# A change to a kernel

A Trainium2 kernel in raw Bass. Each change is traced through the code before it is run; then its result is given, and at the end why.

## The inputs

From the reference program:

~~~python
kernel_name = 'mk_gnn_preln_d2_gnn_r64_4d40ad'
~~~

The reference program's inputs, by name, type and shape:

~~~text
x: float32 [100000, 64]
src: int32 [25000]
dst: int32 [25000]
edge_attr_8: float32 [25000, 8]
L0_gnn_Wq: float32 [64, 64]
L0_gnn_Wk: float32 [64, 64]
L0_gnn_Wv: float32 [64, 64]
L1_gnn_W1l: float32 [64, 128]
L1_gnn_b1: float32 [128]
L1_gnn_W1r: float32 [64, 128]
L1_gnn_W2l: float32 [128, 64]
L1_gnn_b2: float32 [64]
L1_gnn_W2r: float32 [128, 64]
~~~

## The kernel

This version passes the check below.

~~~python
import concourse.bass as bass
from concourse import mybir
from contextlib import ExitStack
N, E, D, HEADS, HID = 100000, 25000, 64, 4, 128
HD = D // HEADS
P = 128
COLS = -(-E // P)
TILES = 4
ROUNDS = COLS // TILES
W = D + HEADS
PAD_KEY = N + TILES * P
TABLE = -(-(PAD_KEY + 1) // (ROUNDS * P // 4)) * (ROUNDS * P // 4)
ROWS = 16
CHUNK = P * ROWS
FULL = N // CHUNK
TAIL = (N - FULL * CHUNK) // ROWS
NB = 4
LEAD = 3
PEEL = 5
EPS = 1e-5
assert COLS == ROUNDS * TILES and FULL + 1 == ROUNDS and FULL * CHUNK + TAIL * ROWS == N
assert (ROUNDS - PEEL) % NB == 0 and TABLE * W % (ROUNDS * P) == 0
ZW = TABLE * W // (ROUNDS * P)
class Chain:
    def __init__(self, eng, sem):
        self.eng, self.sem, self.n, self.g = eng, sem, 0, None
    def link(self, ins):
        self.wait(self.mark(ins))
    def mark(self, ins):
        ins.then_inc(self.sem, 1)
        self.n += 1
        return self.n
    def wait(self, n):
        self.eng.wait_ge(self.sem, n if self.g is None else self.g + n)
def rounds(eng, body, chain=None, first=0):
    start = chain.n - first if chain else 0
    for i in range(PEEL):
        body(i, i, 0)
    per = (chain.n - start) // PEEL if chain else 0
    with eng.Fori(0, (ROUNDS - PEEL) // NB) as g:
        for k in range(PEEL, PEEL + NB):
            if chain:
                chain.g, chain.n = g * (per * NB), start + per * k
            body(g * NB + k, k, g)
            if chain:
                assert chain.n == start + per * (k + 1)
    if chain:
        chain.g, chain.n = None, start + per * ROUNDS
def gnn_kernel(nc, x, src, dst, Wq, Wk, Wv, W1l, b1, W1r, W2l, b2, W2r, out):
    fp32, bf16, i32 = mybir.dt.float32, mybir.dt.bfloat16, mybir.dt.int32
    ALU, ACT, AX = mybir.AluOpType, mybir.ActivationFunctionType, mybir.AxisListType
    V, A, T = nc.vector, nc.scalar, nc.tensor
    ctx = ExitStack()
    with ctx:
        def sb(name, shape, dt=fp32):
            return ctx.enter_context(nc.sbuf_tensor(name, shape, dt))
        def pb(name, shape, dt=fp32):
            return ctx.enter_context(nc.psum_tensor(name, shape, dt))
        def sem(name):
            return ctx.enter_context(nc.semaphore(name))
        def two(make, name, *shape):
            return [make(f"{name}{n}", *shape) for n in range(2)]
        def ring(make, name, *shape):
            return [make(f"{name}{n}", *shape) for n in range(NB)]
        att_sums = nc.dram_tensor("att_sums", [TABLE, W], fp32).ap()
        agg_sums = nc.dram_tensor("agg_sums", [TABLE, W], fp32).ap()
        x1_dram = nc.dram_tensor("x1_dram", [N, D], fp32).ap()
        ident = sb("ident", [P, P])
        upto = sb("upto", [P, TILES * P])
        work = sb("work", [P, ZW])
        zeros = work[:, :]
        mid = work[:, 0:ROWS * D].rearrange("p (r d) -> p r d", d=D)
        eps = sb("eps", [P, 1])
        wqkv = sb("wqkv", [P, 3 * D])
        w1 = sb("w1", [P, HID])
        w2l = sb("w2l", [P, D])
        w2r = sb("w2r", [P, D])
        b1c = sb("b1c", [P, 1])
        b2f = sb("b2f", [3, D])
        b2part = sb("b2part", [3, 3, D], bf16)
        b2rest = sb("b2rest", [3, 2, D])
        b2sel = sb("b2sel", [3, D])
        b2rows = sb("b2rows", [3, 8, D], bf16)
        ones3 = sb("ones3", [3, P], bf16)
        src_key = sb("src_key", [P, ROUNDS, TILES], i32)
        dst_key = sb("dst_key", [P, ROUNDS, TILES], i32)
        spare = sb("spare", [P, ROUNDS, TILES], i32)
        both_keys = sb("both_keys", [P, ROUNDS + LEAD, 2 * TILES], i32)
        x_rows = sb("x_rows", [P, ROUNDS + LEAD, 2 * TILES], i32)
        keys_f = sb("keys_f", [P, 2 * ROUNDS + 1, 2 * TILES])
        dst_row = sb("dst_row", [P, ROUNDS, TILES], i32)
        edge = sb("edge", [P, COLS, D])
        agg = sb("agg", [P, COLS, D])
        inv_dst = sb("inv_dst", [P, ROUNDS, TILES])
        key_col = two(sb, "key_col", [P, 2 * TILES])
        key_row = two(sb, "key_row", [P, TILES * P])
        same = two(sb, "same", [P, TILES, TILES * P])
        count = sb("count", [P, TILES])
        pushed = sb("pushed", [P, TILES])
        sums = ring(sb, "sums", [P, TILES, W])
        sums_out = [s[:].rearrange("p t w -> p (t w)")[:, 0:TILES * D].rearrange("p (t d) -> p t d", d=D) for s in sums]
        sum_row = ring(sb, "sum_row", [P, TILES], i32)
        stats = sb("stats", [P, ROWS, 6])
        mean2 = sb("mean2", [P, ROWS])
        diff = sb("diff", [P, ROWS])
        ssq = sb("ssq", [P, ROWS])
        ssq2 = sb("ssq2", [P, ROWS])
        logv = sb("logv", [P, ROWS])
        rstd = sb("rstd", [P, ROWS])
        rows_x = ring(sb, "rows_x", [P, 2 * TILES], i32)
        rows_att = ring(sb, "rows_att", [P, TILES], i32)
        rows_agg = ring(sb, "rows_agg", [P, 2 * TILES], i32)
        agg_got = ring(sb, "agg_got", [P, 2 * TILES, W])
        x_pair = [t[:].rearrange("p j w -> p (j w)")[:, 0:TILES * 2 * D].rearrange("p (j e d) -> p j e d", e=2, d=D) for t in agg_got]
        att_got = [t[:, 0:TILES, :] for t in agg_got]
        catT = two(sb, "catT", [P, 4 * P])
        gT = two(sb, "gT", [P, 4 * P])
        h_mid, h_pair = (t[:].rearrange("p (j e d) -> p j e d", e=2, d=D) for t in gT)
        hT = catT[0]
        q_sb = sb("q_sb", [P, TILES, D])
        qk = sb("qk", [P, TILES, D])
        att = sb("att", [P, TILES, HEADS])
        att_c = sb("att_c", [P, TILES, HEADS])
        vals = two(sb, "vals", [P, TILES, W])
        z_inv = sb("z_inv", [P, TILES, HEADS])
        x1_e = sb("x1_e", [P, TILES, D])
        h_e = two(sb, "h_e", [P, TILES, W])
        inv_e = sb("inv_e", [P, 2 * TILES])
        msg = [t[:].rearrange("p t w -> p (t w)")[:, 0:TILES * D].rearrange("p (t d) -> p t d", d=D) for t in vals]
        xb = [sb(f"xb{n}", [P, ROWS, D]) for n in range(NB)]
        tb = [sb(f"tb{n}", [P, ROWS, W]) for n in range(NB)]
        cat_e = [t[:].rearrange("p r w -> p (r w)")[:, 0:TILES * 2 * D].rearrange("p (j e d) -> p j e d", e=2, d=D) for t in tb[0:2]]
        zn = sb("zn", [P, ROWS, HEADS])
        cat = [same[n][:].rearrange("p j (r e d) -> p (j r) e d", e=2, d=D) for n in range(2)]
        inv_n = sb("inv_n", [P, ROWS])
        bank = pb("bank", [P, 8, 512])
        KEYS, HT, SUMS = bank[:, 0, :], bank[:, 1, :], [bank[:, 4, :], bank[:, 5, :]]
        QKV = bank[:, 2:4, 0:6 * D].rearrange("p a (t w) -> p a t w", t=2)
        CATT, G, Y = bank[:, 2:4, :], [bank[:, 1, :], bank[:, 6, :]], [bank[:, 7, :], bank[:, 5, :]]
        MSG = [bank[:, 6, :], bank[:, 7, :]]
        s_w, s_keys = sem("weights_in"), sem("edges_in")
        s_fill, s_mask, s_ones = sem("filled"), sem("masks_made"), sem("constants_set")
        s_plain = sem("masks_filled")
        s_z0, s_z1, s_zo = sem("att_sums_zeroed"), sem("agg_sums_zeroed"), sem("spare_rows_zeroed")
        s_ready = sem("keys_ready")
        s_b2 = sem("b2_ready")
        v_step, a_step = sem("vector_step"), sem("scalar_step")
        key_staged, keys_T, key_rows = sem("key_staged"), sem("keys_transposed"), sem("key_rows_copied")
        same_done, sum_done = sem("same_done"), sem("sum_done")
        sums_ready, row_ready = sem("sums_ready"), sem("sum_row_ready")
        scattered = sem("scattered")
        waits_met = sem("waits_met")
        rx_ready, ra_ready, rg_ready = sem("rows_x_ready"), sem("rows_att_ready"), sem("rows_agg_ready")
        got_x, got_att, got_agg = ring(sem, "got_x"), ring(sem, "got_att"), ring(sem, "got_agg")
        ssq_ready, rstd_ready = sem("ssq_ready"), sem("rstd_ready")
        h_ready, hT_done, hT_copied = sem("h_ready"), sem("hT_done"), sem("hT_copied")
        qkv_done, q_copied, att_ready, exp_ready = sem("qkv_done"), sem("q_copied"), sem("att_ready"), sem("exp_ready")
        vals_ready, kept_x, kept_h = sem("vals_ready"), sem("kept_x"), sem("kept_h")
        he_ready = sem("h_edge_ready")
        loaded = [sem(f"chunk_loaded{n}") for n in range(NB)]
        stored = [sem(f"chunk_stored{n}") for n in range(NB)]
        x1_ready = sem("x1_ready")
        cat_ready, cat_e_agg, cat_e_h = sem("cat_ready"), sem("cat_e_agg_ready"), sem("cat_e_h_ready")
        catT_done, catT_copied, g_done, g_ready = sem("catT_done"), sem("catT_copied"), sem("g_done"), sem("g_ready")
        w2_done = sem("w2_done")
        y_read, msg_ready, agg_kept = sem("y_read"), sem("messages_ready"), sem("agg_kept")
        msgT_done, msgT_copied = sem("edge_catT_done"), sem("edge_catT_copied")
        eg_done, eg_ready, w2l_done = sem("edge_g_done"), sem("edge_g_ready"), sem("w2l_done")
        def chunk_of(t, width):
            return t[0:FULL * CHUNK, :].rearrange("(c p r) w -> c p (r w)", p=P, r=ROWS), \
                t[FULL * CHUNK:N, :].rearrange("(p r) w -> p (r w)", r=ROWS)
        x_c, x_t = chunk_of(x, D)
        att_c_, att_t = chunk_of(att_sums, W)
        agg_c, agg_t = chunk_of(agg_sums, W)
        x1_c, x1_t = chunk_of(x1_dram, D)
        out_c, out_t = chunk_of(out, D)
        def bcast(col, inner):
            return col.unsqueeze(len(col.shape)).broadcast_to([*col.shape, inner])
        block = ctx.enter_context(nc.Block())
        @block.sync
        def _(sp):
            last = E - (P - 1) * COLS
            for key, given in ((src_key, src), (dst_key, dst)):
                flat = key[:].rearrange("p a b -> p (a b)")
                if key is src_key:
                    sp.wait_ge(s_fill, 2)
                sp.dma_start(flat[0:P - 1, :], given[0:(P - 1) * COLS].rearrange("(p c) -> p c", c=COLS)).then_inc(s_keys, 16)
                sp.dma_start(flat[P - 1:P, 0:last], given[(P - 1) * COLS:E].rearrange("(p c) -> p c", p=1)).then_inc(s_keys, 16)
            sp.wait_ge(s_fill, 3)
            for to, of in ((wqkv[0:D, 0:D], Wq), (wqkv[D:P, D:2 * D], Wk), (wqkv[D:P, 2 * D:3 * D], Wv),
                           (w1[0:D, :], W1l), (w1[D:P, :], W1r), (w2l[:, :], W2l), (w2r[:, :], W2r),
                           (b1c[:, :], b1.rearrange("(p a) -> p a", a=1)),
                           (b2f[:, :], b2.rearrange("(a n) -> a n", a=1).broadcast_to([3, D]))):
                sp.dma_start(to, of).then_inc(s_w, 16)
            sp.wait_ge(s_fill, 4)
            att_flat, agg_flat = (t.rearrange("n w -> (n w)").rearrange("(c p f) -> c p f", c=ROUNDS, p=P)
                                  for t in (att_sums, agg_sums))
            with sp.Fori(0, ROUNDS) as c:
                sp.dma_start(att_flat[c], zeros).then_inc(s_z0, 16)
            with sp.Fori(0, ROUNDS - LEAD) as c:
                sp.wait_ge(h_ready, c + 1)
                sp.dma_start(agg_flat[c], zeros).then_inc(s_z1, 16)
            for c in range(ROUNDS - LEAD, ROUNDS):
                sp.dma_start(agg_flat[c], zeros).then_inc(s_z1, 16)
            sp.dma_start(out[N:TABLE, :].rearrange("(p r) w -> p (r w)", p=P), zeros[:, 0:(TABLE - N) * D // P]).then_inc(s_zo, 16)
            def load(k, c, whole, x_from, t_from):
                n = k % NB
                if whole:
                    sp.dma_start(xb[n][:].rearrange("p r w -> p (r w)"), x_from[0][c - 1]).then_inc(loaded[n], 16)
                    sp.dma_start(tb[n][:].rearrange("p r w -> p (r w)"), t_from[0][c - 1]).then_inc(loaded[n], 16)
                else:
                    sp.dma_start(xb[n][0:TAIL].rearrange("p r w -> p (r w)"), x_from[1]).then_inc(loaded[n], 16)
                    sp.dma_start(tb[n][0:TAIL].rearrange("p r w -> p (r w)"), t_from[1]).then_inc(loaded[n], 16)
            def stream(x_from, t_from, to, ready, per, before):
                load(0, 0, False, x_from, t_from)
                for i in range(1, NB - 1):
                    load(i, i, True, x_from, t_from)
                def body(i, k, g):
                    n = k % NB
                    if k + NB - 1 < ROUNDS:
                        if k:
                            sp.wait_ge(stored[(k - 1) % NB], (g + (k - 1) // NB + 1) * 16 + before[(k - 1) % NB])
                        load(k + NB - 1, i + NB - 1, True, x_from, t_from)
                    sp.wait_ge(ready, (i + 1) * per)
                    sp.dma_start(to[0][i - 1] if k else to[1], xb[n][0:P if k else TAIL].rearrange("p r w -> p (r w)")).then_inc(stored[n], 16)
                for i in range(PEEL):
                    body(i, i, 0)
                with sp.Fori(0, (ROUNDS - PEEL) // NB - 1) as g:
                    for k in range(PEEL, PEEL + NB):
                        body(g * NB + k, k, g)
                for i in range(ROUNDS - NB, ROUNDS):
                    body(i, i, 0)
            uses = [16 * len(range(n, ROUNDS, NB)) for n in range(NB)]
            sp.wait_ge(scattered, 64 * ROUNDS)
            stream((x_c, x_t), (att_c_, att_t), (x1_c, x1_t), x1_ready, 1, [0] * NB)
            for n in range(NB):
                sp.wait_ge(stored[n], uses[n])
            sp.wait_ge(scattered, 2 * 64 * ROUNDS)
            stream((x1_c, x1_t), (agg_c, agg_t), (out_c, out_t), y_read, 2, uses)
            for n in range(NB):
                sp.wait_ge(stored[n], 2 * uses[n])
            sp.wait_ge(s_zo, 16)
        @block.gpsimd
        def _(pool):
            G_ = nc.gpsimd
            G_.memset(src_key[:], PAD_KEY).then_inc(s_fill, 1)
            G_.memset(dst_key[:], PAD_KEY).then_inc(s_fill, 1)
            G_.memset(wqkv[:], 0.0).then_inc(s_fill, 1)
            G_.memset(zeros, 0.0).then_inc(s_fill, 1)
            G_.memset(ident[:], 0.0).then_inc(s_plain, 1)
            G_.memset(upto[:], 1.0).then_inc(s_plain, 1)
            G_.iota(spare[:], pattern=[[0, ROUNDS], [P, TILES]], base=N, channel_multiplier=1).then_inc(s_mask, 1)
            pool.wait_ge(s_plain, 2)
            G_.affine_select(out=ident[:], in_=ident[:], compare_op=ALU.not_equal, fill=1.0, base=0,
                             pattern=[[-1, P]], channel_multiplier=1).then_inc(s_mask, 1)
            G_.affine_select(out=upto[:, (TILES - 1) * P:], in_=upto[:, (TILES - 1) * P:], compare_op=ALU.is_ge, fill=0.0, base=0,
                             pattern=[[-1, P]], channel_multiplier=1).then_inc(s_mask, 1)
            def after_waits():
                pool.sem_inc(waits_met, 1)
            def gather(to, table, rows, c, s):
                pool.indirect_dma_start(out=to, out_offset=None, in_=table,
                                        in_offset=bass.IndirectOffsetOnAxis(ap=rows[:, c:c + 1], axis=0)).then_inc(s, 16)
            def scatter(b, k, table, of):
                pool.wait_ge(sums_ready, b + 1)
                pool.wait_ge(row_ready, b + 1)
                if k:
                    pool.wait_ge(scattered, 64 * b)
                after_waits()
                for j in range(TILES):
                    pool.indirect_dma_start(out=table, out_offset=bass.IndirectOffsetOnAxis(ap=sum_row[k % NB][:, j:j + 1], axis=0),
                                            in_=of[k % NB][:, j, :], in_offset=None, compute_op=ALU.add).then_inc(scattered, 16)
            def attention(i, k, g):
                pool.wait_ge(rx_ready, i + 1)
                if k >= NB:
                    pool.wait_ge(h_ready, i - NB + 1)
                    pool.wait_ge(kept_x, i - NB + 1)
                after_waits()
                for j in range(TILES):
                    for end in range(2):
                        gather(x_pair[k % NB][:, j, end, :], x, rows_x[k % NB], end * TILES + j, got_x[k % NB])
                if k == LEAD:
                    pool.wait_ge(s_z0, 16 * ROUNDS)
                if k >= LEAD:
                    scatter(i - LEAD, k - LEAD, att_sums, sums)
            rounds(pool, attention)
            for i in range(ROUNDS - LEAD, ROUNDS):
                scatter(i, i, att_sums, sums)
            pool.wait_ge(scattered, 64 * ROUNDS)
            pool.wait_ge(s_z1, 16 * ROUNDS)
            def sage(i, k, g):
                pool.wait_ge(ra_ready, i + 1)
                if k >= NB:
                    pool.wait_ge(he_ready, i - NB + 1)
                after_waits()
                for j in range(TILES):
                    gather(att_got[k % NB][:, j, :], att_sums, rows_att[k % NB], j, got_att[k % NB])
                if k >= LEAD:
                    scatter(i - LEAD + ROUNDS, k - LEAD + ROUNDS, agg_sums, sums)
            rounds(pool, sage)
            for i in range(2 * ROUNDS - LEAD, 2 * ROUNDS):
                scatter(i, i, agg_sums, sums)
            pool.wait_ge(scattered, 2 * 64 * ROUNDS)
            def messages(i, k, g):
                pool.wait_ge(rg_ready, i + 1)
                if k >= NB:
                    pool.wait_ge(agg_kept, i - NB + 1)
                after_waits()
                for j in range(2 * TILES):
                    gather(agg_got[k % NB][:, j, :], agg_sums, rows_agg[k % NB], j, got_agg[k % NB])
            rounds(pool, messages)
            for n in range(NB):
                pool.wait_ge(stored[n], 2 * 16 * len(range(n, ROUNDS, NB)))
            pool.wait_ge(s_zo, 16)
            rounds(pool, lambda i, k, g: scatter(i + 2 * ROUNDS, k + 2 * ROUNDS, out, sums_out))
            pool.wait_ge(scattered, 3 * 64 * ROUNDS)
        @block.vector
        def _(dve):
            chain = Chain(dve, v_step)
            link = chain.link
            V.memset(eps[:], EPS).then_inc(s_ones, 1)
            V.memset(ones3[:], 1.0).then_inc(s_ones, 1)
            V.memset(xb[0][:], 0.0).then_inc(s_ones, 1)
            V.memset(tb[0][:], 0.0).then_inc(s_ones, 1)
            for n in range(2):
                V.memset(h_e[n][:, :, D:W], 0.0).then_inc(s_ones, 1)
            dve.wait_ge(s_ones, 6)
            for n in range(2):
                V.memset(h_e[n][:, :, D:D + 1], 1.0).then_inc(s_ones, 1)
            dve.wait_ge(s_keys, 64)
            dve.wait_ge(s_mask, 3)
            V.memset(both_keys[:, ROUNDS:, :], 0)
            V.memset(x_rows[:, ROUNDS:, :], 0)
            for n, key in enumerate((src_key, dst_key)):
                one = slice(n * TILES, (n + 1) * TILES)
                half = keys_f[:, n * ROUNDS:(n + 1) * ROUNDS]
                V.tensor_copy(half[:, :, 0:TILES], key[:])
                V.tensor_tensor(half[:, :, TILES:], spare[:], key[:], ALU.subtract)
                V.tensor_scalar(x_rows[:, 0:ROUNDS, one], key[:], float(N - 1), None, ALU.min)
                link(V.tensor_copy(both_keys[:, 0:ROUNDS, one], key[:]))
            V.tensor_copy(keys_f[:, 2 * ROUNDS, :], keys_f[:, ROUNDS, :])
            dve.wait_ge(s_w, 16 * 9)
            link(V.tensor_copy(b2part[:, 0, :], b2f[:]))
            link(V.tensor_tensor(b2rest[:, 0, :], b2f[:], b2part[:, 0, :], ALU.subtract))
            link(V.tensor_copy(b2part[:, 1, :], b2rest[:, 0, :]))
            link(V.tensor_tensor(b2rest[:, 1, :], b2rest[:, 0, :], b2part[:, 1, :], ALU.subtract))
            link(V.tensor_copy(b2part[:, 2, :], b2rest[:, 1, :]))
            link(V.tensor_scalar(b2sel[:], b2part[:, 0, :], ident[0:3, 0:1], None, ALU.mult))
            for n in (1, 2):
                link(V.scalar_tensor_tensor(out=b2sel[:], in0=b2part[:, n, :], scalar=ident[0:3, n:n + 1], in1=b2sel[:],
                                            op0=ALU.mult, op1=ALU.add))
            V.tensor_copy(b2rows[:], b2sel[:].unsqueeze(1).broadcast_to([3, 8, D])).then_inc(s_b2, 1)
            def stage(rows, table, c, ready, width=2 * TILES):
                V.tensor_copy(rows[:], table[:, c, 0:width]).then_inc(ready, 1)
            def stage_first(rows, table, ready, width=2 * TILES):
                for n in range(LEAD):
                    stage(rows[n], table, n, ready, width)
            def stage_keys(k, slot):
                V.tensor_copy(key_col[k % 2][:], keys_f[:, slot, :]).then_inc(key_staged, 1)
            stage_first(rows_x, x_rows, rx_ready)
            stage_keys(0, 0)
            def compare(b, k, sums_only=False):
                dve.wait_ge(key_staged, b + 1)
                dve.wait_ge(key_rows, b + 1)
                if k >= 2:
                    dve.wait_ge(sum_done, b - 1)
                for j in range(TILES):
                    w = (j + 1) * P
                    if sums_only:
                        ins = V.tensor_scalar(same[k % 2][:, j, 0:w], key_row[k % 2][:, 0:w], key_col[k % 2][:, j:j + 1],
                                              None, ALU.is_equal)
                    else:
                        ins = V.scalar_tensor_tensor(out=same[k % 2][:, j, 0:w], in0=key_row[k % 2][:, 0:w],
                                                     scalar=key_col[k % 2][:, j:j + 1], in1=upto[:, (TILES - 1 - j) * P:],
                                                     op0=ALU.is_equal, op1=ALU.mult, accum_out=count[:, j:j + 1])
                ins.then_inc(same_done, 1)
            def target(b, k, keep=None):
                dve.wait_ge(same_done, b + 1)
                if k >= NB:
                    dve.wait_ge(scattered, 64 * (b - NB + 1))
                key = key_col[k % 2]
                link(V.scalar_tensor_tensor(out=pushed[:], in0=count[:], scalar=1.0, in1=key[:, TILES:], op0=ALU.is_gt, op1=ALU.mult))
                if keep is not None:
                    V.tensor_tensor(keep, pushed[:], key[:, 0:TILES], ALU.add)
                V.tensor_tensor(sum_row[k % NB][:], pushed[:], key[:, 0:TILES], ALU.add).then_inc(row_ready, 1)
            def statistics(of, n):
                for r in range(n):
                    ins = V.bn_stats(stats[:, r, :], of[:, r, :])
                link(ins)
                even, odd = stats[:, 0:n, 0:3], stats[:, 0:n, 3:6]
                V.tensor_tensor(mean2[:, 0:n], even[:, :, 1], odd[:, :, 1], ALU.add)
                V.tensor_tensor(ssq2[:, 0:n], even[:, :, 2], odd[:, :, 2], ALU.add)
                link(V.tensor_tensor(diff[:, 0:n], even[:, :, 1], odd[:, :, 1], ALU.subtract))
                link(V.scalar_tensor_tensor(out=diff[:, 0:n], in0=diff[:, 0:n], scalar=float(D // 4), in1=diff[:, 0:n], op0=ALU.mult, op1=ALU.mult))
                V.tensor_tensor(ssq[:, 0:n], ssq2[:, 0:n], diff[:, 0:n], ALU.add).then_inc(ssq_ready, 1)
            def normalise(of, to, middle, n, r):
                link(V.scalar_tensor_tensor(out=middle, in0=bcast(mean2[:, 0:n], D), scalar=-0.5, in1=of, op0=ALU.mult, op1=ALU.add))
                dve.wait_ge(rstd_ready, r + 1)
                return V.scalar_tensor_tensor(out=to, in0=middle, scalar=0.0, in1=bcast(rstd[:, 0:n], D), op0=ALU.max, op1=ALU.mult)
            def by_head(t):
                return t.rearrange("p t (h d) -> p t h d", h=HEADS)
            def scores(i, k):
                dve.wait_ge(qkv_done, i + 1)
                dve.wait_ge(q_copied, i + 1)
                link(V.tensor_tensor(qk[:].rearrange("p (a t) d -> p a t d", a=2), QKV[:, :, :, D:2 * D],
                                     q_sb[:].rearrange("p (a t) d -> p a t d", a=2), ALU.mult))
                link(V.reduce_sum(att[:], by_head(qk[:]), axis=AX.X))
                V.tensor_scalar(att_c[:], att[:], 10.0, -10.0, ALU.min, ALU.max).then_inc(att_ready, 1)
            def weighted(i, k):
                dve.wait_ge(exp_ready, i + 1)
                for a in range(2):
                    tiles = slice(2 * a, 2 * a + 2)
                    ins = V.tensor_tensor(by_head(vals[k % 2][:, tiles, 0:D]), by_head(QKV[:, a, :, 2 * D:3 * D]),
                                          bcast(vals[k % 2][:, tiles, D:W], HD), ALU.mult)
                ins.then_inc(vals_ready, 1)
            def attention(i, k, g):
                stage(rows_x[(k + LEAD) % NB], x_rows, i + LEAD, rx_ready)
                dve.wait_ge(got_x[k % NB], (g + k // NB + 1) * 128)
                pair = x_pair[k % NB].rearrange("p j e d -> p (j e) d")
                statistics(pair, 2 * TILES)
                stage_keys(k + 1, i + 1)
                compare(i, k)
                if k:
                    scores(i - 1, k - 1)
                normalise(pair, h_pair.rearrange("p j e d -> p (j e) d"), h_mid.rearrange("p j e d -> p (j e) d"),
                          2 * TILES, i).then_inc(h_ready, 1)
                if k:
                    weighted(i - 1, k - 1)
                target(i, k)
            rounds(dve, attention, chain, first=2)
            scores(ROUNDS - 1, ROUNDS - 1)
            weighted(ROUNDS - 1, ROUNDS - 1)
            stage_first(rows_att, both_keys, ra_ready, TILES)
            dve.wait_ge(kept_x, ROUNDS)
            def sage(i, k, g):
                n, b, kb = k % NB, i + ROUNDS, k + ROUNDS
                stage(rows_att[(k + LEAD) % NB], both_keys, i + LEAD, ra_ready, TILES)
                got, sums_n = att_got[n], tb[n]
                dve.wait_ge(got_att[n], (g + k // NB + 1) * 64)
                e_sum = chain.mark(V.tensor_scalar(z_inv[:], got[:, :, D:W], 1e-8, None, ALU.add))
                dve.wait_ge(loaded[n], (g + k // NB + 1) * 32)
                n_sum = chain.mark(V.tensor_scalar(zn[:], sums_n[:, :, D:W], 1e-8, None, ALU.add))
                chain.wait(e_sum)
                e_inv = chain.mark(V.reciprocal(z_inv[:], z_inv[:]))
                chain.wait(n_sum)
                n_inv = chain.mark(V.reciprocal(zn[:], zn[:]))
                chain.wait(e_inv)
                e_mul = chain.mark(V.tensor_tensor(by_head(x1_e[:]), by_head(got[:, :, 0:D]), bcast(z_inv[:], HD), ALU.mult))
                chain.wait(n_inv)
                n_mul = chain.mark(V.tensor_tensor(by_head(sums_n[:, :, 0:D]), by_head(sums_n[:, :, 0:D]), bcast(zn[:], HD), ALU.mult))
                chain.wait(e_mul)
                e_add = chain.mark(V.tensor_tensor(x1_e[:], x1_e[:], edge[:, bass.ts(i, TILES), :], ALU.add))
                chain.wait(n_mul)
                V.tensor_tensor(xb[n][:], xb[n][:], sums_n[:, :, 0:D], ALU.add).then_inc(x1_ready, 1)
                chain.wait(e_add)
                statistics(x1_e[:], TILES)
                stage_keys(kb + 1, b + 1)
                compare(b, kb)
                if k >= 2:
                    dve.wait_ge(kept_h, i - 1)
                normalise(x1_e[:], h_e[k % 2][:, :, 0:D], h_mid[:, :, 0, :], TILES, b).then_inc(he_ready, 1)
                target(b, kb, dst_row[:, i, :])
            rounds(dve, sage, chain)
            stage_first(rows_agg, both_keys, rg_ready)
            dve.wait_ge(sum_done, 2 * ROUNDS)
            dve.wait_ge(s_z1, 16 * ROUNDS)
            dve.wait_ge(s_zo, 16)
            def output(i, k):
                n = k % NB
                for half in range(2):
                    rows8 = slice(8 * half, 8 * half + 8)
                    dve.wait_ge(w2_done, i * 4 + 2 * half + 2)
                    V.tensor_tensor(xb[n][:, rows8, :], xb[n][:, rows8, :], Y[half].rearrange("p (r d) -> p r d", d=D),
                                    ALU.add).then_inc(y_read, 1)
            def nodes(i, k, g):
                u, n = k % 2, k % NB
                stage(rows_agg[(k + LEAD) % NB], both_keys, i + LEAD, rg_ready)
                dve.wait_ge(loaded[n], (g + k // NB + 1) * 32 + 32 * len(range(n, ROUNDS, NB)))
                statistics(xb[n][:], ROWS)
                link(V.tensor_scalar(inv_n[:], tb[n][:, :, D], 1.0, None, ALU.max))
                link(V.reciprocal(inv_n[:], inv_n[:]))
                if k >= 2:
                    dve.wait_ge(catT_done, i * 4 - 4)
                V.tensor_tensor(cat[u][:, :, 0, :], tb[n][:, :, 0:D], bcast(inv_n[:], D), ALU.mult)
                normalise(xb[n][:], cat[u][:, :, 1, :], mid, ROWS, i + 2 * ROUNDS).then_inc(cat_ready, 1)
                if k >= 2:
                    output(i - 2, k - 2)
                dve.wait_ge(got_agg[n], (g + k // NB + 1) * 128)
                link(V.tensor_scalar(inv_e[:], agg_got[n][:, :, D], 1.0, None, ALU.max))
                link(V.reciprocal(inv_e[:], inv_e[:]))
                V.tensor_copy(inv_dst[:, i, :], inv_e[:, TILES:])
                V.tensor_tensor(agg[:, bass.ts(i, TILES), :], agg_got[n][:, 0:TILES, 0:D], bcast(inv_e[:, 0:TILES], D),
                                ALU.mult).then_inc(agg_kept, 1)
            rounds(dve, nodes, chain)
            output(ROUNDS - 2, ROUNDS - 2)
            output(ROUNDS - 1, ROUNDS - 1)
            dve.wait_ge(agg_kept, ROUNDS)
            def means(i, k):
                if k >= 2:
                    dve.wait_ge(msgT_done, i - 1)
                V.tensor_copy(cat_e[k % 2][:, :, 0, :], agg[:, bass.ts(i, TILES), :]).then_inc(cat_e_agg, 1)
            def message(i, k):
                dve.wait_ge(w2l_done, i + 1)
                if k >= 2:
                    dve.wait_ge(sum_done, i - 1 + 2 * ROUNDS)
                V.tensor_tensor(msg[k % 2], MSG[k % 2][:, 0:TILES * D].rearrange("p (t d) -> p t d", d=D),
                                bcast(inv_dst[:, i, :], D), ALU.mult).then_inc(msg_ready, 1)
            means(0, 0)
            def last_sums(i, k, g):
                b, kb = i + 2 * ROUNDS, k + 2 * ROUNDS
                dve.wait_ge(same_done, b)
                stage_keys(kb + 1, i + ROUNDS + 1)
                dve.wait_ge(scattered, 64 * (b - NB + 1))
                V.tensor_copy(sum_row[kb % NB][:], dst_row[:, i, :]).then_inc(row_ready, 1)
                if k:
                    means(i, k)
                compare(b, kb, sums_only=True)
                if k:
                    message(i - 1, k - 1)
            rounds(dve, last_sums, chain)
            message(ROUNDS - 1, ROUNDS - 1)
        @block.scalar
        def _(act):
            chain = Chain(act, a_step)
            def copy_keys(b, k):
                act.wait_ge(keys_T, b + 1)
                if k >= 2:
                    act.wait_ge(same_done, b - 1)
                A.copy(key_row[k % 2][:], KEYS[:, :]).then_inc(key_rows, 1)
            def rsqrt(n, r):
                act.wait_ge(ssq_ready, r + 1)
                chain.link(A.activation(logv[:, 0:n], ssq[:, 0:n], ACT.Ln, bias=eps[:, 0:1], scale=1.0 / D))
                A.activation(rstd[:, 0:n], logv[:, 0:n], ACT.Exp, scale=-0.5).then_inc(rstd_ready, 1)
            def copy_sums(b, k, to, width):
                act.wait_ge(sum_done, b + 1)
                if k >= NB:
                    act.wait_ge(scattered, 64 * (b - NB + 1))
                A.copy(to[k % NB][:, :, :].rearrange("p t w -> p (t w)"), SUMS[k % 2][:, 0:TILES * width]).then_inc(sums_ready, 1)
            A.preload_act_table_set("natural_log_exp_and_others")
            act.wait_ge(s_ones, 8)
            act.wait_ge(s_w, 16 * 9)
            def q_and_exp(i, k):
                act.wait_ge(qkv_done, i + 1)
                if k:
                    act.wait_ge(att_ready, i)
                A.copy(q_sb[:].rearrange("p (a t) d -> p a t d", a=2), QKV[:, :, :, 0:D]).then_inc(q_copied, 1)
                act.wait_ge(att_ready, i + 1)
                if k >= 2:
                    act.wait_ge(sum_done, i - 1)
                A.activation(vals[k % 2][:, :, D:W], att_c[:], ACT.Exp).then_inc(exp_ready, 1)
            copy_keys(0, 0)
            def attention(i, k, g):
                act.wait_ge(got_x[k % NB], (g + k // NB + 1) * 128)
                A.copy(edge[:, bass.ts(i, TILES), :], x_pair[k % NB][:, :, 0, :]).then_inc(kept_x, 1)
                rsqrt(2 * TILES, i)
                if k:
                    q_and_exp(i - 1, k - 1)
                act.wait_ge(hT_done, i + 1)
                A.copy(hT[:], HT[:, :]).then_inc(hT_copied, 1)
                if k:
                    copy_sums(i - 1, k - 1, sums, W)
                copy_keys(i + 1, k + 1)
            rounds(act, attention, chain)
            q_and_exp(ROUNDS - 1, ROUNDS - 1)
            copy_sums(ROUNDS - 1, ROUNDS - 1, sums, W)
            def sage(i, k, g):
                b, kb = i + ROUNDS, k + ROUNDS
                rsqrt(TILES, b)
                act.wait_ge(he_ready, i + 1)
                A.copy(edge[:, bass.ts(i, TILES), :], h_e[k % 2][:, :, 0:D]).then_inc(kept_h, 1)
                copy_keys(b + 1, kb + 1)
                copy_sums(b, kb, sums, W)
            rounds(act, sage, chain)
            act.wait_ge(kept_h, ROUNDS)
            def group(i, k, q):
                n, kn = i * 4 + q, k * 4 + q
                act.wait_ge(catT_done, n + 1)
                if kn >= 2:
                    act.wait_ge(g_done, n - 1)
                A.copy(catT[kn % 2][:], CATT[:, kn % 2, :]).then_inc(catT_copied, 1)
                if kn:
                    relu(n - 1, kn - 1)
            def relu(n, kn):
                act.wait_ge(g_done, n + 1)
                if kn >= 2:
                    act.wait_ge(w2_done, n - 1)
                A.activation(gT[kn % 2][:], G[kn % 2], ACT.Relu, bias=b1c[:, 0:1]).then_inc(g_ready, 1)
            def nodes(i, k, g):
                if k:
                    group(i - 1, k - 1, 0)
                    group(i - 1, k - 1, 1)
                rsqrt(ROWS, i + 2 * ROUNDS)
                if k:
                    group(i - 1, k - 1, 2)
                    group(i - 1, k - 1, 3)
            rounds(act, nodes, chain)
            for q in range(4):
                group(ROUNDS - 1, ROUNDS - 1, q)
            relu(4 * ROUNDS - 1, 4 * ROUNDS - 1)
            def edge_h(i, k):
                if k >= 2:
                    act.wait_ge(msgT_done, i - 1)
                A.copy(cat_e[k % 2][:, :, 1, :], edge[:, bass.ts(i, TILES), :]).then_inc(cat_e_h, 1)
            def edge_group(i, k):
                act.wait_ge(msgT_done, i + 1)
                if k:
                    act.wait_ge(eg_done, i)
                A.copy(catT[0][:], CATT[:, 0, :]).then_inc(msgT_copied, 1)
            def edge_relu(i, k):
                act.wait_ge(eg_done, i + 1)
                if k:
                    act.wait_ge(w2l_done, i)
                A.activation(gT[0][:], G[0], ACT.Relu, bias=b1c[:, 0:1]).then_inc(eg_ready, 1)
            act.wait_ge(w2_done, 4 * ROUNDS)
            edge_h(0, 0)
            def last_sums(i, k, g):
                b, kb = i + 2 * ROUNDS, k + 2 * ROUNDS
                if k:
                    edge_h(i, k)
                edge_group(i, k)
                if k:
                    copy_sums(b - 1, kb - 1, sums_out, D)
                edge_relu(i, k)
                copy_keys(b + 1, kb + 1)
            rounds(act, last_sums, chain)
            copy_sums(3 * ROUNDS - 1, 3 * ROUNDS - 1, sums_out, D)
        @block.tensor
        def _(pe):
            def transpose_keys(b, k):
                pe.wait_ge(key_staged, b + 1)
                if k:
                    pe.wait_ge(key_rows, b)
                for j in range(TILES):
                    ins = T.transpose(KEYS[:, j * P:(j + 1) * P], key_col[k % 2][:, j:j + 1].broadcast_to([P, P]), ident[:])
                ins.then_inc(keys_T, 1)
            def sum_up(b, k, values, width):
                pe.wait_ge(same_done, b + 1)
                if k >= 2:
                    pe.wait_ge(sums_ready, b - 1)
                for i in range(TILES):
                    for j in range(i, TILES):
                        ins = T.matmul(SUMS[k % 2][:, i * width:(i + 1) * width], same[k % 2][:, j, i * P:(i + 1) * P],
                                       values(j), start=(j == i), stop=(j == TILES - 1))
                ins.then_inc(sum_done, 1)
            pe.wait_ge(s_mask, 3)
            pe.wait_ge(s_ones, 8)
            pe.wait_ge(s_w, 16 * 9)
            transpose_keys(0, 0)
            def sum_attention(i, k):
                pe.wait_ge(vals_ready, i + 1)
                sum_up(i, k, lambda j: vals[k % 2][:, j, :], W)
            def attention(i, k, g):
                pe.wait_ge(h_ready, i + 1)
                if k:
                    pe.wait_ge(hT_copied, i)
                for j in range(TILES):
                    ins = T.transpose(HT[:, j * P:(j + 1) * P], h_pair[:, j].rearrange("p e d -> p (e d)"), ident[:])
                ins.then_inc(hT_done, 1)
                if k:
                    sum_attention(i - 1, k - 1)
                transpose_keys(i + 1, k + 1)
                pe.wait_ge(hT_copied, i + 1)
                for j in range(TILES):
                    ins = T.matmul(QKV[:, j // 2, j % 2, :], hT[:, j * P:(j + 1) * P], wqkv[:], start=True, stop=True)
                ins.then_inc(qkv_done, 1)
            rounds(pe, attention)
            sum_attention(ROUNDS - 1, ROUNDS - 1)
            def sage(i, k, g):
                b, kb = i + ROUNDS, k + ROUNDS
                transpose_keys(b + 1, kb + 1)
                pe.wait_ge(he_ready, i + 1)
                sum_up(b, kb, lambda j: h_e[k % 2][:, j, :], W)
            rounds(pe, sage)
            pe.wait_ge(sums_ready, 2 * ROUNDS)
            pe.wait_ge(s_b2, 1)
            def times_w1(n, kn):
                pe.wait_ge(catT_copied, n + 1)
                if kn >= 2:
                    pe.wait_ge(g_ready, n - 1)
                T.matmul(G[kn % 2], w1[:], catT[kn % 2][:], start=True, stop=True).then_inc(g_done, 1)
            def times_w2(i, k, q):
                n, kn = i * 4 + q, k * 4 + q
                pe.wait_ge(g_ready, n + 1)
                half = q // 2
                if q % 2 == 0:
                    if k:
                        pe.wait_ge(y_read, i * 2 + half - 1)
                    T.matmul(Y[half], ones3[:], b2rows[:].rearrange("p a d -> p (a d)"), start=True, stop=False)
                for t in range(4):
                    at = (q % 2 * 4 + t) * D
                    ins = T.matmul(Y[half][:, at:at + D], gT[kn % 2][:, t * P:(t + 1) * P], w2r[:], start=False,
                                   stop=(q % 2 == 1 and t == 3))
                ins.then_inc(w2_done, 1)
            def nodes(i, k, g):
                for q in range(4):
                    n, kn = i * 4 + q, k * 4 + q
                    if q == 0:
                        pe.wait_ge(cat_ready, i + 1)
                    if kn >= 2:
                        pe.wait_ge(catT_copied, n - 1)
                    for t in range(4):
                        ins = T.transpose(CATT[:, kn % 2, t * P:(t + 1) * P], cat[k % 2][:, 4 * q + t].rearrange("p e d -> p (e d)"), ident[:])
                    ins.then_inc(catT_done, 1)
                    if kn >= 1:
                        times_w1(n - 1, kn - 1)
                    if kn >= 2:
                        if q >= 2:
                            times_w2(i, k, q - 2)
                        else:
                            times_w2(i - 1, k - 1, q + 2)
            rounds(pe, nodes)
            times_w1(4 * ROUNDS - 1, 4 * ROUNDS - 1)
            times_w2(ROUNDS - 1, ROUNDS - 1, 2)
            times_w2(ROUNDS - 1, ROUNDS - 1, 3)
            pe.wait_ge(y_read, 2 * ROUNDS)
            def edge_transposes(i, k):
                pe.wait_ge(cat_e_agg, i + 1)
                pe.wait_ge(cat_e_h, i + 1)
                if k:
                    pe.wait_ge(msgT_copied, i)
                for t in range(TILES):
                    ins = T.transpose(CATT[:, 0, t * P:(t + 1) * P], cat_e[k % 2][:, t].rearrange("p e d -> p (e d)"), ident[:])
                ins.then_inc(msgT_done, 1)
            def edge_w1(i, k):
                pe.wait_ge(msgT_copied, i + 1)
                if k:
                    pe.wait_ge(eg_ready, i)
                T.matmul(G[0], w1[:], catT[0][:], start=True, stop=True).then_inc(eg_done, 1)
            def edge_w2(i, k):
                pe.wait_ge(eg_ready, i + 1)
                if k >= 2:
                    pe.wait_ge(msg_ready, i - 1)
                for t in range(TILES):
                    ins = T.matmul(MSG[k % 2][:, t * D:(t + 1) * D], gT[0][:, t * P:(t + 1) * P], w2l[:], start=True, stop=True)
                ins.then_inc(w2l_done, 1)
            def sum_messages(i, k):
                b, kb = i + 2 * ROUNDS, k + 2 * ROUNDS
                pe.wait_ge(msg_ready, i + 1)
                sum_up(b, kb, lambda j: msg[k % 2][:, j, :], D)
            def last_sums(i, k, g):
                edge_transposes(i, k)
                if k:
                    sum_messages(i - 1, k - 1)
                edge_w1(i, k)
                transpose_keys(i + 2 * ROUNDS + 1, k + 2 * ROUNDS + 1)
                edge_w2(i, k)
            rounds(pe, last_sums)
            sum_messages(ROUNDS - 1, ROUNDS - 1)
_INS = ["x", "src", "dst", "L0_gnn_Wq", "L0_gnn_Wk", "L0_gnn_Wv", "L1_gnn_W1l", "L1_gnn_b1", "L1_gnn_W1r",
        "L1_gnn_W2l", "L1_gnn_b2", "L1_gnn_W2r"]
def kernel(**inputs):
    import numpy as np
    import concourse.bacc as bacc
    from concourse.bass_utils import run_bass_kernel_spmd
    nc = bacc.Bacc("TRN2", target_bir_lowering=False, num_devices=1)
    arrays, args = {}, []
    for name in _INS:
        a = np.ascontiguousarray(inputs[name])
        arrays[f"in_{name}"] = a
        args.append(nc.dram_tensor(f"in_{name}", a.shape, mybir.dt.from_np(a.dtype), kind="ExternalInput").ap())
    out = nc.dram_tensor("out", (TABLE, D), mybir.dt.float32, kind="ExternalOutput").ap()
    gnn_kernel(nc, *args, out)
    r = run_bass_kernel_spmd(nc, [arrays], core_ids=[0])
    return r.results[0]["out"][0:N]
~~~

## The check

Each version is built for the chip and then run in the instruction-level simulator with its race detector on. The run must end, and the outputs must be finite and agree with the reference within bounds. A version can fail by a data race, a semaphore race, a deadlock, NaN or inf, wrong values, a read of memory that it has not written, or a refusal by the build. The simulator fills memory that was never written with NaN and refuses most reads of bytes that still belong to an earlier tile.

## Change 1, to the kernel above

~~~diff
--- before.py
+++ after.py
@@ -91,7 +91,7 @@
         dst_row = sb("dst_row", [P, ROUNDS, TILES], i32)
         edge = sb("edge", [P, COLS, D])
         agg = sb("agg", [P, COLS, D])
-        inv_dst = sb("inv_dst", [P, ROUNDS, TILES])
+        inv = sb("inv", [P, ROUNDS, 2 * TILES])
         key_col = two(sb, "key_col", [P, 2 * TILES])
         key_row = two(sb, "key_row", [P, TILES * P])
         same = two(sb, "same", [P, TILES, TILES * P])
@@ -125,7 +125,6 @@
         z_inv = sb("z_inv", [P, TILES, HEADS])
         x1_e = sb("x1_e", [P, TILES, D])
         h_e = two(sb, "h_e", [P, TILES, W])
-        inv_e = sb("inv_e", [P, 2 * TILES])
         msg = [t[:].rearrange("p t w -> p (t w)")[:, 0:TILES * D].rearrange("p (t d) -> p t d", d=D) for t in vals]
         xb = [sb(f"xb{n}", [P, ROWS, D]) for n in range(NB)]
         tb = [sb(f"tb{n}", [P, ROWS, W]) for n in range(NB)]
@@ -203,24 +202,27 @@
             for c in range(ROUNDS - LEAD, ROUNDS):
                 sp.dma_start(agg_flat[c], zeros).then_inc(s_z1, 16)
             sp.dma_start(out[N:TABLE, :].rearrange("(p r) w -> p (r w)", p=P), zeros[:, 0:(TABLE - N) * D // P]).then_inc(s_zo, 16)
-            def load(k, c, whole, x_from, t_from):
+            def load_x(k, c, whole, x_from):
                 n = k % NB
-                if whole:
-                    sp.dma_start(xb[n][:].rearrange("p r w -> p (r w)"), x_from[0][c - 1]).then_inc(loaded[n], 16)
-                    sp.dma_start(tb[n][:].rearrange("p r w -> p (r w)"), t_from[0][c - 1]).then_inc(loaded[n], 16)
-                else:
-                    sp.dma_start(xb[n][0:TAIL].rearrange("p r w -> p (r w)"), x_from[1]).then_inc(loaded[n], 16)
-                    sp.dma_start(tb[n][0:TAIL].rearrange("p r w -> p (r w)"), t_from[1]).then_inc(loaded[n], 16)
-            def stream(x_from, t_from, to, ready, per, before):
-                load(0, 0, False, x_from, t_from)
-                for i in range(1, NB - 1):
-                    load(i, i, True, x_from, t_from)
+                rows = xb[n][0:P if whole else TAIL].rearrange("p r w -> p (r w)")
+                sp.dma_start(rows, x_from[0][c - 1] if whole else x_from[1]).then_inc(loaded[n], 16)
+            def load_sums(k, c, whole, t_from):
+                n = k % NB
+                rows = tb[n][0:P if whole else TAIL].rearrange("p r w -> p (r w)")
+                sp.dma_start(rows, t_from[0][c - 1] if whole else t_from[1]).then_inc(loaded[n], 16)
+            def stream(x_from, t_from, to, ready, per, before, batches):
+                for i in range(NB - 1):
+                    load_x(i, i, i > 0, x_from)
+                sp.wait_ge(scattered, 64 * batches)
+                for i in range(NB - 1):
+                    load_sums(i, i, i > 0, t_from)
                 def body(i, k, g):
                     n = k % NB
                     if k + NB - 1 < ROUNDS:
                         if k:
                             sp.wait_ge(stored[(k - 1) % NB], (g + (k - 1) // NB + 1) * 16 + before[(k - 1) % NB])
-                        load(k + NB - 1, i + NB - 1, True, x_from, t_from)
+                        load_x(k + NB - 1, i + NB - 1, True, x_from)
+                        load_sums(k + NB - 1, i + NB - 1, True, t_from)
                     sp.wait_ge(ready, (i + 1) * per)
                     sp.dma_start(to[0][i - 1] if k else to[1], xb[n][0:P if k else TAIL].rearrange("p r w -> p (r w)")).then_inc(stored[n], 16)
                 for i in range(PEEL):
@@ -231,12 +233,11 @@
                 for i in range(ROUNDS - NB, ROUNDS):
                     body(i, i, 0)
             uses = [16 * len(range(n, ROUNDS, NB)) for n in range(NB)]
-            sp.wait_ge(scattered, 64 * ROUNDS)
-            stream((x_c, x_t), (att_c_, att_t), (x1_c, x1_t), x1_ready, 1, [0] * NB)
+            sp.wait_ge(s_ones, 8)
+            stream((x_c, x_t), (att_c_, att_t), (x1_c, x1_t), x1_ready, 1, [0] * NB, ROUNDS)
             for n in range(NB):
                 sp.wait_ge(stored[n], uses[n])
-            sp.wait_ge(scattered, 2 * 64 * ROUNDS)
-            stream((x1_c, x1_t), (agg_c, agg_t), (out_c, out_t), y_read, 2, uses)
+            stream((x1_c, x1_t), (agg_c, agg_t), (out_c, out_t), y_read, 2, uses, 2 * ROUNDS)
             for n in range(NB):
                 sp.wait_ge(stored[n], 2 * uses[n])
             sp.wait_ge(s_zo, 16)
@@ -382,14 +383,18 @@
                 if keep is not None:
                     V.tensor_tensor(keep, pushed[:], key[:, 0:TILES], ALU.add)
                 V.tensor_tensor(sum_row[k % NB][:], pushed[:], key[:, 0:TILES], ALU.add).then_inc(row_ready, 1)
-            def statistics(of, n):
+            def statistics(of, n, also=lambda: None, then=lambda: None):
                 for r in range(n):
                     ins = V.bn_stats(stats[:, r, :], of[:, r, :])
-                link(ins)
+                landed = chain.mark(ins)
+                also()
+                chain.wait(landed)
                 even, odd = stats[:, 0:n, 0:3], stats[:, 0:n, 3:6]
                 V.tensor_tensor(mean2[:, 0:n], even[:, :, 1], odd[:, :, 1], ALU.add)
+                landed = chain.mark(V.tensor_tensor(diff[:, 0:n], even[:, :, 1], odd[:, :, 1], ALU.subtract))
                 V.tensor_tensor(ssq2[:, 0:n], even[:, :, 2], odd[:, :, 2], ALU.add)
-                link(V.tensor_tensor(diff[:, 0:n], even[:, :, 1], odd[:, :, 1], ALU.subtract))
+                then()
+                chain.wait(landed)
                 link(V.scalar_tensor_tensor(out=diff[:, 0:n], in0=diff[:, 0:n], scalar=float(D // 4), in1=diff[:, 0:n], op0=ALU.mult, op1=ALU.mult))
                 V.tensor_tensor(ssq[:, 0:n], ssq2[:, 0:n], diff[:, 0:n], ALU.add).then_inc(ssq_ready, 1)
             def normalise(of, to, middle, n, r):
@@ -475,35 +480,36 @@
                 u, n = k % 2, k % NB
                 stage(rows_agg[(k + LEAD) % NB], both_keys, i + LEAD, rg_ready)
                 dve.wait_ge(loaded[n], (g + k // NB + 1) * 32 + 32 * len(range(n, ROUNDS, NB)))
-                statistics(xb[n][:], ROWS)
-                link(V.tensor_scalar(inv_n[:], tb[n][:, :, D], 1.0, None, ALU.max))
-                link(V.reciprocal(inv_n[:], inv_n[:]))
+                at_least_1 = []
+                def counts():
+                    at_least_1.append(chain.mark(V.tensor_scalar(inv_n[:], tb[n][:, :, D], 1.0, None, ALU.max)))
+                def inverse():
+                    chain.wait(at_least_1[0])
+                    chain.mark(V.reciprocal(inv_n[:], inv_n[:]))
+                statistics(xb[n][:], ROWS, counts, inverse)
                 if k >= 2:
                     dve.wait_ge(catT_done, i * 4 - 4)
                 V.tensor_tensor(cat[u][:, :, 0, :], tb[n][:, :, 0:D], bcast(inv_n[:], D), ALU.mult)
                 normalise(xb[n][:], cat[u][:, :, 1, :], mid, ROWS, i + 2 * ROUNDS).then_inc(cat_ready, 1)
                 if k >= 2:
                     output(i - 2, k - 2)
-                dve.wait_ge(got_agg[n], (g + k // NB + 1) * 128)
-                link(V.tensor_scalar(inv_e[:], agg_got[n][:, :, D], 1.0, None, ALU.max))
-                link(V.reciprocal(inv_e[:], inv_e[:]))
-                V.tensor_copy(inv_dst[:, i, :], inv_e[:, TILES:])
-                V.tensor_tensor(agg[:, bass.ts(i, TILES), :], agg_got[n][:, 0:TILES, 0:D], bcast(inv_e[:, 0:TILES], D),
-                                ALU.mult).then_inc(agg_kept, 1)
             rounds(dve, nodes, chain)
+            dve.wait_ge(agg_kept, ROUNDS)
+            link(V.tensor_scalar(inv[:], inv[:], 1.0, None, ALU.max))
+            link(V.reciprocal(inv[:], inv[:]))
             output(ROUNDS - 2, ROUNDS - 2)
             output(ROUNDS - 1, ROUNDS - 1)
-            dve.wait_ge(agg_kept, ROUNDS)
             def means(i, k):
                 if k >= 2:
                     dve.wait_ge(msgT_done, i - 1)
-                V.tensor_copy(cat_e[k % 2][:, :, 0, :], agg[:, bass.ts(i, TILES), :]).then_inc(cat_e_agg, 1)
+                V.tensor_tensor(cat_e[k % 2][:, :, 0, :], agg[:, bass.ts(i, TILES), :], bcast(inv[:, i, 0:TILES], D),
+                                ALU.mult).then_inc(cat_e_agg, 1)
             def message(i, k):
                 dve.wait_ge(w2l_done, i + 1)
                 if k >= 2:
                     dve.wait_ge(sum_done, i - 1 + 2 * ROUNDS)
                 V.tensor_tensor(msg[k % 2], MSG[k % 2][:, 0:TILES * D].rearrange("p (t d) -> p t d", d=D),
-                                bcast(inv_dst[:, i, :], D), ALU.mult).then_inc(msg_ready, 1)
+                                bcast(inv[:, i, TILES:], D), ALU.mult).then_inc(msg_ready, 1)
             means(0, 0)
             def last_sums(i, k, g):
                 b, kb = i + 2 * ROUNDS, k + 2 * ROUNDS
@@ -589,6 +595,9 @@
                     group(i - 1, k - 1, 0)
                     group(i - 1, k - 1, 1)
                 rsqrt(ROWS, i + 2 * ROUNDS)
+                act.wait_ge(got_agg[k % NB], (g + k // NB + 1) * 128)
+                A.copy(agg[:, bass.ts(i, TILES), :], agg_got[k % NB][:, 0:TILES, 0:D])
+                A.copy(inv[:, i, :], agg_got[k % NB][:, :, D]).then_inc(agg_kept, 1)
                 if k:
                     group(i - 1, k - 1, 2)
                     group(i - 1, k - 1, 3)
~~~

### Trace

1. Hunks in order.
- `inv_dst` [P,49,4] and `inv_e` go; `inv` [P,49,8] arrives.
- `load` splits into `load_x` and `load_sums`. `stream` issues three x loads, then waits on `scattered`, then issues three sums loads. The sync queue now waits `s_ones` 8 before the first stream.
- `statistics` gains hooks `also` and `then`, and the `diff` subtraction now precedes `ssq2`.
- `nodes` on vector uses the hooks for `inv_n` and loses its `got_agg` wait, both `inv_e` links and the writes of `inv_dst` and `agg`.
- After `nodes`, vector waits `agg_kept`, then clamps and inverts `inv`; `means` multiplies, and `message` reads `inv[:, i, TILES:]`.
- Scalar `nodes` waits `got_agg`, copies `agg` and `inv`, and increments `agg_kept`.

2. Space. `COLS` is 196 and `ROUNDS` is 49. `inv` takes 49*8*4 = 1568 B; 784+32 = 816 B leave, so growth is 752 B per partition. The old total: `edge` and `agg` 100352, `xb` 16384, `tb` 17408, `same` 16384, `agg_got` 8704, `catT`, `gT` and `key_row` 12288, `work` 4420 (`TABLE` = 101920, `ZW` = 1105), `sums` 4352, `vals` and `h_e` 4352, and about 22300 for the rest. That is about 206970 B, now about 207720 B. The Trainium skill's SBUF page gives about 208 KiB usable, 212992 B. It fits by more than 4 KiB.

3. Early x loads, first stream. Could they collide with `V.memset(xb[0][:], 0.0)`? That memset is among the first six `s_ones` increments; `sp.wait_ge(s_ones, 8)` needs all eight. No attention code touches `xb`. `tb` loads still follow `scattered` 64*49 = 3136, so `att_sums` is complete when read.

4. Early x loads, second stream. They read `x1_dram` and write `xb[0..2]`. Before them, `sp.wait_ge(stored[n], uses[n])` runs for all four slots, so every store of `x1_dram` has landed and every read of `xb` by those stores is over; vector's own accesses precede `x1_ready`, which precedes each store. The sums loads wait for `scattered` 6272. Ordered.

5. `loaded` counts. Each chunk still gives 16+16. Slot 0, trip 0: x gives 16 early, sums 16 later, and vector waits 32, which needs both in full. The next load into a slot comes only after `stored` of its previous chunk, hence after vector passed the earlier wait. Slot 0's second-phase base is 32*13. No foreign increment can meet a wait.

6. Hooks. In `nodes`, let the bn mark be m. `counts` is m+1, the `diff` subtraction m+2, `reciprocal` m+3 after waiting m+1, the squared `diff` m+4, normalise m+5. So `per` is 6 in every trip, peeled or not, and the assertion in `rounds` holds. `ssq2` carries no mark, but it is issued before m+4 and the link waits m+4; vector is strict FIFO, so `ssq` reads settled data. `cat` reads `inv_n` after m+4, which covers m+3. For attention and sage the mark count of `statistics` stays 3.

7. Removed wait. The block taken from vector held `dve.wait_ge(got_agg[n], (g + k // NB + 1) * 128)`. Besides guarding `agg_got`, did it guard anything else? Vector opens each trip with `stage(rows_agg[(k + LEAD) % NB], both_keys, i + LEAD, rg_ready)`. With `LEAD` 3 and `NB` 4, trip i writes slot (i+3)%4 = (i-1)%4. Pool's `messages(i-1)` reads that slot as gather offsets: `gather(agg_got[k % NB][:, j, :], agg_sums, rows_agg[k % NB], j, got_agg[k % NB])`. Formerly trip i-1 ended only after its eight gathers had completed, so the overwrite in trip i was ordered.

8. Does another wait carry that order now? Run the first trips. `stage_first` fills slots 0, 1, 2. Vector trip 0 stages slot 3, waits `loaded[0]`, runs statistics, multiplies into `cat[0]`, and in `normalise` waits `rstd_ready` 99. Scalar trip 0 calls `rsqrt(ROWS, ...)` first and only afterwards waits `got_agg[0]` 128, so `rstd_ready` 99 says nothing of the gathers. Trip 0 has no `catT_done` wait and no `output`. Vector trip 1 then writes `rows_agg[0]` at once, while pool's gathers of trip 0 may still be reading `rows_agg[0]`.

9. Middle trip, i = 10. Vector writes slot 13%4 = 1, used by gathers of trip 9. During trip 9 vector saw `rstd_ready` of trip 9, which scalar raises after finishing trip 8, hence after `got_agg` of trip 8. It also saw `output(7)` through `w2_done` 32, whose groups scalar runs in its trip 8. Neither reaches `got_agg` of trip 9. Pool may not even have issued those gathers: `messages(9)` waits `agg_kept` 6 and `rg_ready` 10, and vector waits on no pool signal. The last trip, 48, writes slot 3 against the gathers of trip 47 in the same way.

10. Could `loaded` close it by the back door? In the second stream the sync queue waits on `scattered` (already full), `stored` and `y_read`, none raised by these gathers. Nothing closes it. The two accesses are an SBUF write by vector and an index read by pool's gathers, left unordered. A late gather would also take rows for trip i+3.

11. Remaining places. Scalar's copies into `agg` and `inv` follow `got_agg`, and `agg_kept` on the second copy covers both by FIFO, so pool's reuse of `agg_got` after `agg_kept` i-3 is ordered. Vector's `wait_ge(agg_kept, ROUNDS)` precedes every read of `inv` and `agg`, and its two links order the in-place steps. Scalar waits on pool, pool on `rg_ready` and earlier `agg_kept`; vector stages ahead, so no cycle appears.

12. Forecast. The sync split, hooks and scalar copies hold. The lost `got_agg` wait leaves `rows_agg` overwritten with no order after the gathers that read it, starting at trip 1 of `nodes`. It is unordered on every schedule, so a race report should come before any wrong value.

Verdict before the run: it fails with a data race (chance of passing: 6 in 100).

### Result

The version failed with a data race.

~~~text
RaceCondition: Single-core race (core 0)
WRITE(rows_agg0) without proper synchronization with prior op READ(rows_agg0) that updates got_agg0 to 16, but this WRITE only waited on got_agg0 >= 0.
Prior Instruction I-1147 :  PL DMACopy out=[dt.float32@agg_got0_set:[[544, 128], [1, 68]]] in=[dt.float32@agg_sums_set:[[68, 101920], [1, 68]], dt.int32@rows_agg0_set:[[8, 128], [1, 1]], R[Pool_last_index_1145]] queue=qPoolDynamic mode=Copy oob_is_err=True cce_op=AluOpType.bypass single_packet=False ant_dge_precooked=False  update:S[got_agg0]+=16
Current Instruction I-2912 : DVE TensorCopy out=[dt.int32@rows_agg0_set:[[8, 128], [1, 8]]] in=[dt.int32@both_keys_set+32:[[416, 128], [1, 8]]]  update:S[rows_agg_ready]++1
~~~

## Trying a fix

Steps 7 and 8 found it: I-2912 is `stage` in trip 1 of `nodes`, I-1147 a trip-0 gather adding 16 to `got_agg0`, and the vector wait stands at 0. The deleted `got_agg` wait returns; `rows_x` and `rows_att` keep theirs.

~~~diff
--- before.py
+++ after.py
@@ -494,4 +494,5 @@
                 if k >= 2:
                     output(i - 2, k - 2)
+                dve.wait_ge(got_agg[n], (g + k // NB + 1) * 128)
             rounds(dve, nodes, chain)
             dve.wait_ge(agg_kept, ROUNDS)
~~~

Each vector trip again ends only after its eight gathers, 8*16 = 128 per use of the slot, so the next `stage` cannot overtake their index reads. Scalar still does the copies. The next increments of that slot need a later `rg_ready`, hence follow this wait. Pool needs only `agg_kept` of trip i-4, so no cycle appears, and marks stay at 6. A fault hidden in the scalar copies or early loads is the remaining risk. Chance of passing: 90 in 100.

The patched version passed the check.

The pass confirms that the restored wait orders the index reads before the next `stage`; the patched version was not run on a chip. It cures the fault. It gives up vector's freedom to start a trip before the previous trip's gathers land, while the scalar copies stay. "Pool needs only `agg_kept` of trip i-4" is false: `messages` also waits `rg_ready` i+1, which vector raises in its trip i-3 (the first three come from `stage_first`), so there is still no cycle. No run tested the sync or hook hunks alone.

## Why change 1 failed

Engines are independent and order only through semaphores, as the Trainium skill's page "Trainium Architecture — The Big Picture" says. Vector may rewrite offsets only behind a wait, its own or one reached through another engine, that passes only once the gathers reading them have completed. Before the change, the wait closing each vector trip gave that order, besides guarding the gathered data. A chip could be harmed: a late gather for trip 0 could fetch the rows of trip 4 (not run).

The trace in hindsight. The forecast was right. Steps 7 and 8 decided it and hold.

Step 9 is incomplete in one detail: `output(7)` through `w2_done` 32, "whose groups scalar runs in its trip 8". The calls `group(7, q)` do run there, but `w2_done` 32 also needs `g_ready` 32, which is `relu(31)`, and that is called inside `group(8, 0)`, in scalar's trip 9. It still precedes that trip's `got_agg` wait, so the conclusion stands.

The mark count of 6 and the `loaded` counts recount correctly. The race report does not settle by itself that the moved x loads and hooks are safe, but the patched version keeps them and passed the check.

To carry over. When a consumer's wait on a gather moves to another engine, check which buffers the old engine rewrites under that wait, the gather's offset slots included, and not just the gathered data.
